# A change to a kernel

A Trainium2 kernel in raw Bass. Each change is traced through the code before it is run; then its result is given, and at the end why.

## The reference

~~~python
import numpy as np
import jax
import jax.numpy as jnp
def _softmax(x, axis=-1):
    return jax.nn.softmax(x, axis=axis)
def _gelu(x):
    return jax.nn.gelu(x, approximate=True)
def _silu(x):
    return jax.nn.silu(x)
def _sigmoid(x):
    return jax.nn.sigmoid(x)
def _layernorm(x, axis=-1, eps=1e-5):
    m = jnp.mean(x, axis=axis, keepdims=True)
    v = jnp.var(x, axis=axis, keepdims=True)
    return (x - m) / jnp.sqrt(v + eps)
def _scatter_add(tgt, idx, src, axis=0):
    return tgt.at[idx].add(src)
def _segment_sum(src, seg, n):
    return jax.ops.segment_sum(src, seg, n)
kernel_name = 'mk_adj_resnorm_d1_adj_64_16c427'
def setup_inputs(seed: int = 0):
    np.random.seed(seed)
    _w = jnp.asarray
    def _rec_inputs():
        import jax
        import jax.numpy as jnp
        _gk = jax.random.key(seed)
        x = -9.806e-05 + 1 * jax.random.normal(jax.random.fold_in(_gk, 1), (8192, 64), jnp.float32)
        _a = jax.random.bernoulli(jax.random.fold_in(_gk, 2), 0.00195312, (8192, 8192))
        _a = jnp.logical_or(_a, jnp.swapaxes(_a, -1, -2))
        _a = jnp.logical_or(_a, jnp.eye(8192, dtype=bool))
        _af = _a.astype(jnp.float32)
        adj = _af
        return x, adj
    x, adj = _rec_inputs()
    def _L0_gnn_setup():
        import jax, jax.numpy as jnp
        import numpy as np
        N, D_IN, D_OUT = (8192, 64, 64)
        MAX_NEIGH = 100
        DECAY = 0.5
        key = jax.random.key(seed)
        k1, k2, k3, k4 = jax.random.split(key, 4)
        stdv = 1.0 / np.sqrt(D_OUT)
        inputs = {'input': jax.random.normal(k1, (N, D_IN), dtype=jnp.float32), 'adj': jax.random.randint(k2, (N, N), 0, 2).astype(jnp.float32), 'weight': jax.random.uniform(k3, (D_IN, D_OUT), minval=-stdv, maxval=stdv, dtype=jnp.float32), 'bias': jax.random.uniform(k4, (D_OUT,), minval=-stdv, maxval=stdv, dtype=jnp.float32)}
        return inputs
    _L0_gnn_all = _L0_gnn_setup()
    _L0_gnn_in = {k: v for k, v in _L0_gnn_all.items() if k in ('weight', 'bias', )}
    del _L0_gnn_all
    return {
        "x": x,
        "adj": adj,
        "L0_gnn_weight": _L0_gnn_in["weight"],
        "L0_gnn_bias": _L0_gnn_in["bias"],
    }
def reference(x, adj, L0_gnn_weight, L0_gnn_bias):
    import jax
    import jax.numpy as jnp
    def _L0_gnn_ref(input, adj, weight, bias):
        import jax, jax.numpy as jnp
        import numpy as np
        N, D_IN, D_OUT = (8192, 64, 64)
        MAX_NEIGH = 100
        DECAY = 0.5
        support = input @ weight
        mask = (adj != 0).astype(support.dtype)
        rank = jnp.cumsum(mask, axis=1)
        deg = rank[:, -1:]
        k = jnp.minimum(deg, float(MAX_NEIGH))
        pos = rank - (deg - k)
        w = mask * jnp.where(pos > 0, DECAY ** (k - pos), 0.0)
        out = w @ support + bias
        return out
    x = _layernorm(x + _L0_gnn_ref(x, adj, L0_gnn_weight, L0_gnn_bias), axis=-1)
    return x
_drawn_inputs = setup_inputs
def setup_inputs(seed=0):
    import zlib
    import numpy as np
    out = dict(_drawn_inputs(seed))
    spreads = {}
    factors = {}
    for name, (base, spread) in spreads.items():
        noise = np.random.default_rng([zlib.crc32(name.encode()), seed]).standard_normal(out[name].shape)
        drawn = base * np.exp(spread * noise) if base else spread * noise
        out[name] = jnp.asarray(drawn.astype(out[name].dtype))
    for name, factor in factors.items():
        out[name] = (out[name] * factor).astype(out[name].dtype)
    return out
~~~

## The kernel

This version passes the check below.

~~~python
def bass_decayed_graph_layernorm(nc, x_columns, adj_blocks, weight, bias, out):
    from contextlib import ExitStack
    from concourse import mybir
    fp32, bf16, fp16 = mybir.dt.float32, mybir.dt.bfloat16, mybir.dt.float16
    u16, i32 = mybir.dt.uint16, mybir.dt.int32
    ALU = mybir.AluOpType
    ACT = mybir.ActivationFunctionType
    AX = mybir.AxisListType
    P = 128
    D, N = x_columns.shape
    GROUPS, BLOCKS, ROWS = adj_blocks.shape[1], adj_blocks.shape[3], adj_blocks.shape[4]
    CHAINS = 2
    CS = range(CHAINS)
    SLABS = N // (ROWS * CHAINS)
    PAIRS = N // P // 2
    STEPS = SLABS * PAIRS
    BANK = 512
    HALVES = ROWS // BANK
    TILES = ROWS // P
    HI, LO, OVER = 0, 1, 2
    UNITS = 8
    MASKS = {HI: 8, LO: 6}
    X_BUFFERS = 2
    AHEAD = [3, 2, 1, 1]
    TWO = 2
    X_LOAD, X_MASK = 6, 12
    WTS = 4
    ADD_X, TURN = 2, (3, 4)
    NORM_FIRST, NORM_LAST = (6, 8), (8, 10)
    PARTS = 2
    assert PARTS * D == P
    MAX_NEIGH = 100
    OWN = 128
    START = OWN - MAX_NEIGH
    SMALL = 127 - MAX_NEIGH
    TOP = 14
    BIAS, MANTISSA = 127, 23
    EPS = 1e-5
    HALF = N // 2
    PREP = BANK // D
    PREPS = N // P // PREP
    LEFT = 2 * PAIRS
    ADDED, TURNED, STATS, MOMENTS, VAR, CENTRED, SCALED = range(1, 8)
    NORM = SCALED
    with ExitStack() as ctx:
        def sb(name, shape, dt):
            return ctx.enter_context(nc.sbuf_tensor(name, shape, dt))
        def pb(name, shape, dt):
            return ctx.enter_context(nc.psum_tensor(name, shape, dt))
        def sem(name):
            return ctx.enter_context(nc.semaphore(name))
        adj_ring = [sb(f"adj_ring{r}", [P, CHAINS, ROWS], fp32) for r in range(UNITS)]
        mask = {b: [sb(f"mask_{name}{i}", [P, CHAINS, ROWS], bf16) for i in range(MASKS[b])]
                for b, name in ((HI, "hi"), (LO, "lo"))}
        left_adj = sb("left_adj", [LEFT, CHAINS, ROWS], fp32)
        left = [sb(f"left{i}", [P, CHAINS, ROWS], bf16) for i in range(X_BUFFERS)]
        wts = [[sb(f"wts{c}_{i}", [P, ROWS], bf16) for i in range(WTS)] for c in CS]
        x_cols = sb("x_cols", [P, HALF], fp32)
        x_left = sb("x_left", [P, LEFT], fp32)
        w_sb = sb("w_sb", [P, D], fp32)
        sup_first = sb("sup_first", [P, PREP * D], fp32)
        largest = sb("largest", [P, PREPS], fp32)
        largest_row = sb("largest_row", [P, 1], fp32)
        exponent = sb("exponent", [1, 4], fp32)
        scales = sb("scales", [P, 3], fp32)
        ident = sb("ident", [P, P], fp32)
        ones_f = sb("ones_f", [1, P], fp32)
        but_first = sb("but_first", [1, P], fp32)
        support = sb("support", [P, PAIRS, 2, PARTS, D], fp16)
        sup_left = sb("sup_left", [P, PARTS, D], fp16)
        count_hi = sb("count_hi", [P, P], bf16)
        count_lo = sb("count_lo", [P, P], bf16)
        count_all = sb("count_all", [P, P], bf16)
        count_left = sb("count_left", [P, P], bf16)
        bias_sb = sb("bias_sb", [P, 1], fp32)
        sums = [sb(f"sums{c}", [P, ROWS], fp32) for c in CS]
        y = [sb(f"y{c}", [P, TILES, D], fp32) for c in CS]
        halves = [sb(f"halves{c}", [P, TILES, 6], fp32) for c in CS]
        moments = [sb(f"moments{c}", [P, TILES, 2], fp32) for c in CS]
        var = [sb(f"var{c}", [P, TILES], fp32) for c in CS]
        inv = [sb(f"inv{c}", [P, TILES], fp32) for c in CS]
        minus_half = sb("minus_half", [P, TILES], fp32)
        result = [sb(f"result{c}", [P, TILES, D], fp32) for c in CS]
        count = [pb(f"count{c}", [P, ROWS], fp32) for c in CS]
        acc = [pb(f"acc{c}", [P, ROWS], fp32) for c in CS]
        prep_bank = [t[:, h * BANK:(h + 1) * BANK] for t in count + acc for h in range(HALVES)]
        turned, spread_scales = count[0][0:1, 0:P], count[0][:, P:P + 3]
        left_bank = count[0][0:LEFT, 2 * P:2 * P + D]
        prep_steps = [(quarter, b) for first in (0, 1) for b in (LO, HI) for quarter in (first, first + 2)]
        def of_step(s, part):
            quarter, b = prep_steps[s]
            return support[:, quarter * PREP:(quarter + 1) * PREP, b, part, :]
        def unscaled(s):
            return (prep_bank[s] if s else sup_first[:, :]).rearrange("p (t d) -> p t d", d=D)
        def up_scale(s):
            return scales[:, 2:3] if prep_steps[s][1] == LO else scales[:, 0:1]
        const_steps = sem("const_steps")
        consts_made = sem("consts_made")
        w_loaded = sem("w_loaded")
        cols_loaded = [sem(f"cols_loaded{h}") for h in range(2)]
        bias_loaded = sem("bias_loaded")
        x_left_made = sem("x_left_made")
        sup_summed = sem("sup_summed")
        left_summed = sem("left_summed")
        first_copied = sem("first_copied")
        scale_steps = sem("scale_steps")
        largest_found = sem("largest_found")
        turned_made = sem("turned_made")
        scales_spread = sem("scales_spread")
        scales_made = sem("scales_made")
        sup_upper = sem("sup_upper")
        sup_lower = sem("sup_lower")
        adj_loaded = [sem(f"adj_loaded{r}") for r in range(UNITS)]
        left_loaded = sem("left_loaded")
        mask_ready = {HI: sem("hi_ready"), LO: sem("lo_ready")}
        left_ready = sem("left_ready")
        carried = [sem(f"carried{c}") for c in CS]
        row_saved = [sem(f"row_saved{i}") for i in range(MASKS[HI])]
        counted = [sem(f"counted{c}") for c in CS]
        wts_ready = [sem(f"wts_ready{c}") for c in CS]
        summed = [sem(f"summed{c}") for c in CS]
        sums_copied = [sem(f"sums_copied{c}") for c in CS]
        freed = [sem(f"freed{c}") for c in CS]
        turns_made = [sem(f"turns_made{c}") for c in CS]
        norm_steps = [sem(f"norm_steps{c}") for c in CS]
        inverted = [sem(f"inverted{c}") for c in CS]
        stored = [sem(f"stored{c}") for c in CS]
        stored_last = [sem(f"stored_last{c}") for c in CS]
        evictions = []
        for i in range(STEPS):
            evictions += [(LO, i), (HI, i)]
            if i > 0 and i % PAIRS == 0:
                evictions.append((OVER, i // PAIRS - 1))
        evictions.append((OVER, SLABS - 1))
        number = {what: e for e, what in enumerate(evictions)}
        def turning(e):
            b, i = evictions[e]
            return i % PAIRS if b == LO and i >= PAIRS and i % PAIRS in TURN else None
        def chains_of(e):
            return [c for c in CS if TURN[c] != turning(e)] + [c for c in CS if TURN[c] == turning(e)]
        carries = []
        for i in range(STEPS):
            carries.append(i)
            if i > 0 and i % PAIRS == 0:
                carries.append((OVER, i // PAIRS - 1))
        carries.append((OVER, SLABS - 1))
        carry_number = {what: k for k, what in enumerate(carries)}
        units = [(HI, 0), (HI, 1)]
        for i in range(STEPS):
            units += [(LO, i), (HI, i + TWO)]
        def compared_by(i):
            return min(len(units), 2 * (i + AHEAD[min(i // PAIRS, SLABS - 1)]) + 4)
        def loads_by(u):
            pieces = sum(3 if units[k] in FIRST else 1 for k in range(u % UNITS, u + 1, UNITS))
            return pieces * 16
        FIRST = [(HI, 0), (HI, 1)]
        def rows_of(b, i):
            return slice(0, 1 if i >= STEPS else P)
        def x_of(slab, c):
            part, first = divmod((c * SLABS + slab) * ROWS, HALF)
            return slice(part * D, (part + 1) * D), slice(first, first + ROWS)
        by_chain = adj_blocks.rearrange("(c s) g p b r -> (s g p) b c r", c=CHAINS)
        block = ctx.enter_context(nc.Block())
        @block.sync
        def _(sp):
            def load(u):
                b, i = units[u]
                slab, n = divmod(i, PAIRS)
                group, block = divmod(2 * n + (b == LO), BLOCKS)
                if u >= UNITS:
                    was, before = units[u - UNITS]
                    sp.wait_ge(mask_ready[was], before + 1)
                tile, loaded = adj_ring[u % UNITS], adj_loaded[u % UNITS]
                first = (slab * GROUPS + group) * P
                if (b, i) in FIRST:
                    cut = 16
                    sp.dma_start(tile[cut:P, :, :], by_chain[cut - 1:P - 1, block, :, :]).then_inc(loaded, 16)
                    sp.dma_start(tile[1:cut, :, :], by_chain[0:cut - 1, block, :, :]).then_inc(loaded, 16)
                    sp.dma_start(tile[0:1, :, :], by_chain[P - 1:P, block, :, :]).then_inc(loaded, 16)
                else:
                    rows = rows_of(b, i)
                    first -= b == HI
                    sp.dma_start(tile[rows, :, :], by_chain[first:first + rows.stop, block, :, :])\
                      .then_inc(loaded, 16)
            def load_left(slab):
                if slab > 0:
                    sp.wait_ge(left_ready, slab)
                for b, p in ((HI, P - 1), (LO, 0)):
                    for c in CS:
                        sp.dma_start(left_adj[b * PAIRS:(b + 1) * PAIRS, c, :],
                                     adj_blocks[c * SLABS + slab, :, p, b::2, :])\
                          .then_inc(left_loaded, 16)
            for h in range(2):
                sp.dma_start(w_sb[h * D:(h + 1) * D, :], weight).then_inc(w_loaded, 16)
            sp.dma_start(x_cols[0:D, :], x_columns[:, 0:HALF]).then_inc(cols_loaded[0], 16)
            for u in range(UNITS):
                load(u)
            sp.dma_start(bias_sb[D:P, :], bias.rearrange("(d a) -> d a", a=1))\
              .then_inc(bias_loaded, 16)
            for u in range(UNITS, len(units)):
                load(u)
                if u % (2 * PAIRS) == 2 * X_LOAD:
                    load_left(u // (2 * PAIRS))
            for c in CS:
                sp.wait_ge(norm_steps[c], SLABS * NORM)
                sp.dma_start(out[c * SLABS + SLABS - 1, :, :, :], result[c][:, :, :])\
                  .then_inc(stored_last[c], 16)
            for c in CS:
                sp.wait_ge(stored[c], (SLABS - 1) * 16)
                sp.wait_ge(stored_last[c], 16)
        @block.gpsimd
        def _(pool):
            def step(made):
                made.then_inc(const_steps, 1)
            for t in (count_hi, count_lo, count_left):
                step(pool.memset(t[:, :], 0.0))
            step(pool.memset(count_all[:, :], -1.0))
            step(pool.memset(ident[:, :], 0.0))
            step(pool.memset(x_left[:, :], 0.0))
            step(pool.memset(but_first[:, :], 1.0))
            pool.wait_ge(const_steps, 7)
            for t, behind in ((count_hi, 1), (count_lo, 0)):
                step(pool.affine_select(out=t[:, :], in_=t[:, :], compare_op=ALU.is_ge, fill=-1.0,
                                        base=behind, pattern=[[1, P]], channel_multiplier=-1))
            pool.wait_ge(const_steps, 9)
            for t, behind in ((count_hi, 1), (count_lo, 0)):
                step(pool.affine_select(out=t[:, :], in_=t[:, :], compare_op=ALU.not_equal,
                                        fill=float(OWN), base=-behind, pattern=[[-1, P]],
                                        channel_multiplier=1))
            pool.wait_ge(const_steps, 11)
            pool.memset(count_hi[0:1, :], -1.0).then_inc(consts_made, 1)
            pool.memset(count_lo[:, 0:1], 1.0 / OWN).then_inc(consts_made, 1)
            pool.memset(count_all[:, 0:1], 1.0 / OWN).then_inc(consts_made, 1)
            pool.memset(but_first[0:1, 0:1], 0.0).then_inc(consts_made, 1)
            pool.affine_select(out=ident[:, :], in_=ident[:, :], compare_op=ALU.not_equal, fill=1.0,
                               base=0, pattern=[[-1, P]], channel_multiplier=1).then_inc(consts_made, 1)
            pool.memset(ones_f[:, :], 1.0).then_inc(consts_made, 1)
            pool.memset(minus_half[:, :], -0.5).then_inc(consts_made, 1)
            pool.memset(bias_sb[0:D, :], 0.0).then_inc(consts_made, 1)
            pool.memset(sup_left[:, :, :], 0.0).then_inc(consts_made, 1)
            pool.wait_ge(consts_made, 9)
            for h in range(2):
                pool.wait_ge(cols_loaded[h], 16)
                if h > 0:
                    pool.wait_ge(x_left_made, h)
                pool.tensor_copy(x_left[h * D:(h + 1) * D, h * PAIRS:(h + 1) * PAIRS]
                                 .rearrange("d (k a) -> d k a", a=2),
                                 x_cols[h * D:(h + 1) * D, :]
                                 .rearrange("d (k a) -> d k a", a=2 * P)[:, :, ::2 * P - 1])\
                    .then_inc(x_left_made, 1)
            pool.wait_ge(x_left_made, 2)
            by_block = count_left[:, 0:LEFT].rearrange("p (k a) -> p k a", a=2)
            steps = 11
            for a, skip, row, value in ((1, 0, PAIRS - 1, OWN + 1.0), (1, 0, LEFT + PAIRS - 1, -1.0),
                                        (0, 0, 2 * PAIRS - 1, OWN + 1.0), (0, 0, LEFT + PAIRS, -1.0),
                                        (0, 1, PAIRS, 1.0)):
                at = by_block[:, skip:PAIRS, a]
                step(pool.affine_select(out=at, in_=at, compare_op=ALU.not_equal, fill=value,
                                        base=skip - row, pattern=[[1, PAIRS - skip]],
                                        channel_multiplier=1))
                steps += 1
                pool.wait_ge(const_steps, steps)
            for t in left:
                pool.memset(t[96:P, :, :], 0.0).then_inc(consts_made, 1)
            pool.wait_ge(consts_made, 11)
            def invert(slab, c):
                pool.wait_ge(norm_steps[c], slab * NORM + VAR)
                pool.tensor_tensor(inv[c][:, :], var[c][:, :], minus_half[:, :], ALU.pow)\
                    .then_inc(inverted[c], 1)
            def store(slab, c):
                pool.wait_ge(norm_steps[c], slab * NORM + SCALED)
                pool.dma_start(out[c * SLABS + slab, :, :, :], result[c][:, :, :])\
                    .then_inc(stored[c], 16)
            def save_row(i):
                slab, n = divmod(i, PAIRS)
                if n == 0 and slab >= X_BUFFERS:
                    for c in CS:
                        pool.wait_ge(counted[c], number[OVER, slab - X_BUFFERS] + 1)
                for c in CS:
                    pool.wait_ge(carried[c], carry_number[i] + 1)
                pool.dma_start(left[slab % X_BUFFERS][LEFT + n:LEFT + n + 1, :, :],
                               mask[HI][i % MASKS[HI]][0:1, :, :]).then_inc(row_saved[i % MASKS[HI]], 16)
            for i in range(STEPS):
                slab, n = divmod(i, PAIRS)
                save_row(i)
                for c in CS:
                    if slab > 0 and n == NORM_FIRST[c]:
                        invert(slab - 1, c)
                    if slab > 0 and n == NORM_LAST[c]:
                        store(slab - 1, c)
            for c in CS:
                invert(SLABS - 1, c)
        @block.scalar
        def _(act):
            act.dma_start(x_cols[D:P, :], x_columns[:, HALF:N]).then_inc(cols_loaded[1], 16)
            act.wait_ge(sup_summed, 1)
            act.activation(sup_first[:, :], prep_bank[0], ACT.Copy).then_inc(first_copied, 1)
            act.wait_ge(scales_made, 1)
            act.activation(of_step(0, 0), unscaled(0), ACT.Copy, scale=up_scale(0)).then_inc(sup_upper, 1)
            act.wait_ge(left_summed, 1)
            act.wait_ge(consts_made, 9)
            act.activation(sup_left[0:LEFT, 0, :], left_bank, ACT.Copy, scale=scales[0:LEFT, 0:1])\
               .then_inc(sup_upper, 1)
            for s in range(1, PREPS):
                act.activation(of_step(s, 0), unscaled(s), ACT.Copy, scale=up_scale(s)).then_inc(sup_upper, 1)
            def weigh(e, c):
                b, i = evictions[e]
                act.wait_ge(counted[c], e + 1)
                if b == HI and i > 1 and i % PAIRS == 1:
                    act.wait_ge(freed[c], i // PAIRS)
                act.activation(wts[c][e % WTS][:, :].bitcast(u16), count[c][:, :], ACT.Relu,
                               scale=float(OWN)).then_inc(wts_ready[c], 1)
            def copy_sums(slab, c):
                act.wait_ge(summed[c], slab + 1)
                if slab > 0:
                    act.wait_ge(turns_made[c], slab)
                else:
                    act.wait_ge(bias_loaded, 16)
                act.activation(sums[c][:, :], acc[c][:, :], ACT.Identity, bias=bias_sb[:, 0:1],
                               scale=scales[:, 1:2]).then_inc(sums_copied[c], 1)
            for e, (b, i) in enumerate(evictions):
                for c in chains_of(e):
                    weigh(e, c)
                if b == LO and i > 1 and i % PAIRS == 1:
                    for c in CS:
                        copy_sums(i // PAIRS - 1, c)
            for c in CS:
                copy_sums(SLABS - 1, c)
        @block.vector
        def _(dve):
            def compare(u):
                b, i = units[u]
                k, rows = i % MASKS[b], rows_of(b, i)
                if i >= MASKS[b]:
                    for c in CS:
                        dve.wait_ge(counted[c], number[b, i - MASKS[b]] + 1)
                    if b == HI:
                        dve.wait_ge(row_saved[k], (i // MASKS[b]) * 16)
                dve.wait_ge(adj_loaded[u % UNITS], loads_by(u))
                dve.tensor_scalar(mask[b][k][rows, :, :], adj_ring[u % UNITS][rows, :, :], 0.0, None,
                                  ALU.not_equal).then_inc(mask_ready[b], 1)
            def compare_left(slab):
                dve.wait_ge(left_loaded, (slab + 1) * 64)
                if slab >= X_BUFFERS:
                    for c in CS:
                        dve.wait_ge(counted[c], number[OVER, slab - X_BUFFERS] + 1)
                dve.tensor_scalar(left[slab % X_BUFFERS][0:LEFT, :, :], left_adj[:, :, :], 0.0, None,
                                  ALU.not_equal).then_inc(left_ready, 1)
            def carry(i, c):
                slab, n = divmod(i, PAIRS)
                row = mask[HI][i % MASKS[HI]][0:1, c, :]
                own = mask[HI][(i + TWO) % MASKS[HI]][0:1, c, :]
                dve.wait_ge(mask_ready[HI], i + TWO + 1)
                if n == 0:
                    dve.tensor_scalar(row, own, float(START), None, ALU.add).then_inc(carried[c], 1)
                else:
                    e = number[LO, i - 1]
                    dve.wait_ge(wts_ready[c], e + 1)
                    dve.tensor_tensor(row, wts[c][e % WTS][0:1, :].bitcast(u16), own, ALU.add)\
                       .then_inc(carried[c], 1)
            def carry_last(slab, c):
                e = number[LO, (slab + 1) * PAIRS - 1]
                dve.wait_ge(wts_ready[c], e + 1)
                dve.wait_ge(consts_made, 11)
                dve.tensor_copy(left[slab % X_BUFFERS][96:97, c, :], wts[c][e % WTS][0:1, :].bitcast(u16))\
                   .then_inc(carried[c], 1)
            def find_largest(s):
                dve.wait_ge(sup_summed, s + 1)
                if s == 0:
                    dve.wait_ge(first_copied, 1)
                dve.tensor_reduce(largest[:, s:s + 1], unscaled(s), AX.XY, ALU.max,
                                  apply_absolute_value=True).then_inc(scale_steps, 1)
            def find_scales():
                dve.wait_ge(scale_steps, PREPS)
                dve.tensor_reduce(largest_row[:, :], largest[:, :], AX.X, ALU.max).then_inc(largest_found, 1)
                dve.wait_ge(turned_made, 1)
                dve.tensor_reduce(exponent[:, 0:1], turned, AX.X, ALU.max).then_inc(scale_steps, 1)
                dve.wait_ge(scale_steps, PREPS + 1)
                bits = exponent[:, :].bitcast(i32)
                dve.tensor_scalar(bits[:, 1:2], bits[:, 0:1], 255 << MANTISSA, None, ALU.bitwise_and)\
                   .then_inc(scale_steps, 1)
                dve.wait_ge(scale_steps, PREPS + 2)
                least = TOP << MANTISSA
                dve.tensor_scalar(bits[:, 3:4], bits[:, 1:2], float(least), float((SMALL - TOP) << MANTISSA),
                                  ALU.max, ALU.add).then_inc(scale_steps, 1)
                dve.wait_ge(scale_steps, PREPS + 3)
                dve.tensor_scalar(bits[:, 2:3], bits[:, 3:4], -1.0,
                                  float((2 * BIAS + SMALL) << MANTISSA), ALU.mult, ALU.add)\
                   .then_inc(scale_steps, 1)
                dve.wait_ge(scales_spread, 1)
                dve.tensor_copy(scales[:, :], spread_scales).then_inc(scales_made, 1)
            def lower(s):
                dve.wait_ge(sup_upper, s + 1 if s == 0 else s + 2)
                dve.scalar_tensor_tensor(out=of_step(s, 1), in0=unscaled(s), scalar=up_scale(s),
                                         in1=of_step(s, 0), op0=ALU.mult, op1=ALU.subtract)\
                   .then_inc(sup_lower, 1)
            def lower_left():
                dve.wait_ge(sup_upper, 2)
                dve.scalar_tensor_tensor(out=sup_left[0:LEFT, 1, :], in0=left_bank, scalar=scales[0:LEFT, 0:1],
                                         in1=sup_left[0:LEFT, 0, :], op0=ALU.mult, op1=ALU.subtract)\
                   .then_inc(sup_lower, 1)
            def add_x(slab, c):
                rows, cols = x_of(slab, c)
                dve.wait_ge(sums_copied[c], slab + 1)
                dve.tensor_tensor(sums[c][rows, :], sums[c][rows, :], x_cols[rows, cols], ALU.add)\
                   .then_inc(norm_steps[c], 1)
            def take_turned(slab, c):
                dve.wait_ge(turns_made[c], slab + 1)
                dve.tensor_reduce(y[c][:, :, :],
                                  count[c][:, :].rearrange("p (t s d) -> p t d s", s=PARTS, d=D), AX.X, ALU.add)\
                   .then_inc(norm_steps[c], 1)
            def norm_first(slab, c):
                dve.wait_ge(norm_steps[c], slab * NORM + TURNED)
                for t in range(TILES):
                    now = dve.bn_stats(halves[c][:, t, :], y[c][:, t, :])
                now.then_inc(norm_steps[c], 1)
                dve.wait_ge(norm_steps[c], slab * NORM + STATS)
                for t in range(TILES):
                    now = dve.bn_aggr(moments[c][:, t, :], halves[c][:, t, :])
                now.then_inc(norm_steps[c], 1)
                dve.wait_ge(norm_steps[c], slab * NORM + MOMENTS)
                dve.tensor_scalar(var[c][:, :], moments[c][:, :, 1], EPS, None, ALU.add)\
                   .then_inc(norm_steps[c], 1)
            def norm_last(slab, c):
                dve.wait_ge(norm_steps[c], slab * NORM + VAR)
                dve.tensor_tensor(y[c][:, :, :], y[c][:, :, :],
                                  moments[c][:, :, 0:1].broadcast_to([P, TILES, D]), ALU.subtract)\
                   .then_inc(norm_steps[c], 1)
                dve.wait_ge(norm_steps[c], slab * NORM + CENTRED)
                dve.wait_ge(inverted[c], slab + 1)
                if slab > 0:
                    dve.wait_ge(stored[c], slab * 16)
                dve.tensor_tensor(result[c][:, :, :], y[c][:, :, :],
                                  inv[c][:, :].rearrange("p (t a) -> p t a", a=1).broadcast_to([P, TILES, D]),
                                  ALU.mult).then_inc(norm_steps[c], 1)
            done = 0
            for s in range(PREPS):
                if s % 2 == 0:
                    compare(done)
                    done += 1
                find_largest(s)
            find_scales()
            lower(0)
            lower_left()
            for s in range(1, PREPS):
                lower(s)
            while done < compared_by(0):
                compare(done)
                done += 1
            for i in range(STEPS):
                slab, n = divmod(i, PAIRS)
                for c in CS:
                    carry(i, c)
                    if done < compared_by(i + 1):
                        compare(done)
                        done += 1
                if n == X_MASK:
                    compare_left(slab)
                for c in CS:
                    if slab > 0 and n == 0:
                        carry_last(slab - 1, c)
                    if slab > 0 and n == ADD_X:
                        add_x(slab - 1, c)
                    if slab > 0 and n == TURN[c]:
                        take_turned(slab - 1, c)
                    if slab > 0 and n == NORM_FIRST[c]:
                        norm_first(slab - 1, c)
                    if slab > 0 and n == NORM_LAST[c]:
                        norm_last(slab - 1, c)
            for c in CS:
                carry_last(SLABS - 1, c)
            for c in CS:
                add_x(SLABS - 1, c)
            for c in CS:
                take_turned(SLABS - 1, c)
            for c in CS:
                norm_first(SLABS - 1, c)
            for c in CS:
                norm_last(SLABS - 1, c)
        @block.tensor
        def _(pe):
            mm = nc.tensor.matmul
            def halves_of(t):
                return [t[:, h * BANK:(h + 1) * BANK] for h in range(HALVES)]
            pe.wait_ge(w_loaded, 32)
            for h in range(2):
                pe.wait_ge(cols_loaded[h], 16)
            for s in range(0, PREPS, 2):
                for t in range(PREP):
                    for now in (s, s + 1):
                        quarter, b = prep_steps[now]
                        part, tile = divmod(N // P - 1 - 2 * (quarter * PREP + t) - b, HALF // P)
                        part = slice(part * D, (part + 1) * D)
                        last = mm(prep_bank[now][:, t * D:(t + 1) * D], x_cols[part, tile * P:(tile + 1) * P],
                                  w_sb[part, :], start=True, stop=True)
                        if t == PREP - 1:
                            last.then_inc(sup_summed, 1)
            pe.wait_ge(x_left_made, 2)
            pe.wait_ge(first_copied, 1)
            pe.wait_ge(consts_made, 9)
            mm(left_bank, x_left[:, :], w_sb[:, :], start=True, stop=True).then_inc(left_summed, 1)
            pe.wait_ge(largest_found, 1)
            nc.tensor.transpose(turned, largest_row[:, :], ident[:, :]).then_inc(turned_made, 1)
            pe.wait_ge(scale_steps, PREPS + 4)
            mm(spread_scales[:, 0:2], ones_f[:, :], exponent[:, 2:4], start=True, stop=True)
            mm(spread_scales[:, 2:3], but_first[:, :], exponent[:, 2:3], start=True, stop=True)\
                .then_inc(scales_spread, 1)
            def count_pair(i, c, b):
                hi, lo = mask[HI][i % MASKS[HI]], mask[LO][i % MASKS[LO]]
                counts = halves_of(count[c])
                if b == LO:
                    pe.wait_ge(mask_ready[LO], i + 1)
                    for h in range(HALVES):
                        mm(counts[h], count_lo[:, :], lo[:, c, h * BANK:(h + 1) * BANK],
                           start=True, stop=False)
                    pe.wait_ge(mask_ready[HI], i + 1)
                    pe.wait_ge(carried[c], carry_number[i] + 1)
                for h in range(HALVES):
                    now = mm(counts[h], (count_all if b == LO else count_hi)[:, :],
                             hi[:, c, h * BANK:(h + 1) * BANK], start=b == HI, stop=True)
                now.then_inc(counted[c], 1)
            def count_left_over(slab, c):
                pe.wait_ge(left_ready, slab + 1)
                pe.wait_ge(carried[c], carry_number[OVER, slab] + 1)
                if c == 0:
                    for k in range(MASKS[HI]):
                        pe.wait_ge(row_saved[k], len(range(k, (slab + 1) * PAIRS, MASKS[HI])) * 16)
                counts = halves_of(count[c])
                for h in range(HALVES):
                    now = mm(counts[h], count_left[:, :], left[slab % X_BUFFERS][:, c, h * BANK:(h + 1) * BANK],
                             start=True, stop=True)
                now.then_inc(counted[c], 1)
            def add_up(e, c):
                b, i = evictions[e]
                slab, n = (i, PAIRS) if b == OVER else divmod(i, PAIRS)
                if e == 0:
                    pe.wait_ge(sup_lower, PREPS + 1)
                first, last = b == LO and n == 0, b == OVER
                if first and slab > 0:
                    pe.wait_ge(sums_copied[c], slab)
                sup = sup_left[:, :, :] if b == OVER else support[:, n, b, :, :]
                sums_of = halves_of(acc[c])
                for h in range(HALVES):
                    now = mm(sums_of[h], sup.rearrange("p s d -> p (s d)"),
                             wts[c][e % WTS][:, h * BANK:(h + 1) * BANK],
                             start=first, stop=last, skip_group_check=True)
                if last:
                    now.then_inc(summed[c], 1)
                if first and slab > 0:
                    now.then_inc(freed[c], 1)
            def turn_sums(slab, c):
                pe.wait_ge(norm_steps[c], slab * NORM + ADDED)
                for t in range(TILES):
                    now = nc.tensor.transpose(count[c][:, t * P:(t + 1) * P], sums[c][:, t * P:(t + 1) * P],
                                              ident[:, :])
                now.then_inc(turns_made[c], 1)
            def added_after(e):
                b, i = evictions[e]
                if b == OVER:
                    return [] if i < SLABS - 1 else [e - 1]
                if i < PAIRS:
                    return [e - 1] if e > 0 else []
                slab, n = divmod(i, PAIRS)
                if (b, n) == (HI, 0):
                    return []
                if (b, n) == (HI, 1):
                    return [number[LO, i - 1], number[HI, i - 1], number[LO, i]]
                return [e - 1]
            pe.wait_ge(sup_lower, 5)
            for e, (b, i) in enumerate(evictions):
                slab, n = divmod(i, PAIRS)
                for c in CS:
                    if TURN[c] == turning(e):
                        pe.wait_ge(wts_ready[c], e)
                        turn_sums(slab - 1, c)
                for c in chains_of(e):
                    if e > 0:
                        pe.wait_ge(wts_ready[c], e)
                    if TURN[c] == turning(e):
                        pe.wait_ge(norm_steps[c], (slab - 1) * NORM + TURNED)
                    if b == OVER:
                        count_left_over(i, c)
                    else:
                        count_pair(i, c, b)
                    for k in added_after(e):
                        add_up(k, c)
            last = len(evictions) - 1
            for c in CS:
                pe.wait_ge(wts_ready[c], last + 1)
                add_up(last, c)
            for c in CS:
                turn_sums(SLABS - 1, c)
def kernel(**inputs):
    import concourse.bacc as bacc
    import numpy as np
    from concourse import mybir
    from concourse.bass_utils import run_bass_kernel_spmd
    P, GROUP, ROWS = 128, 4, 1024
    x, adj = np.asarray(inputs["x"]), np.asarray(inputs["adj"])
    n = x.shape[0]
    adj_blocks = adj.T.reshape(n // (P * GROUP), GROUP, P, n // ROWS, ROWS)[::-1, ::-1].transpose(3, 0, 2, 1, 4)
    laid_out = {
        "x_columns": x.T,
        "adj_blocks": adj_blocks,
        "weight": np.asarray(inputs["L0_gnn_weight"]),
        "bias": np.asarray(inputs["L0_gnn_bias"]),
    }
    nc = bacc.Bacc("TRN2", target_bir_lowering=False, num_devices=1)
    arrays, args = {}, []
    for name, a in laid_out.items():
        a = np.ascontiguousarray(a)
        arrays[f"in_{name}"] = a
        args.append(nc.dram_tensor(f"in_{name}", a.shape, mybir.dt.from_np(a.dtype), kind="ExternalInput").ap())
    out_shape = (n // ROWS, P, ROWS // P, x.shape[1])
    args.append(nc.dram_tensor("out_0", out_shape, mybir.dt.float32, kind="ExternalOutput").ap())
    bass_decayed_graph_layernorm(nc, *args)
    out = run_bass_kernel_spmd(nc, [arrays], core_ids=[0]).results[0]["out_0"]
    return np.ascontiguousarray(out.transpose(0, 2, 1, 3)).reshape(x.shape)
~~~

## The check

Each version is built for the chip and then run in the instruction-level simulator with its race detector on. The run must end, and the outputs must be finite and agree with the reference within bounds. A version can fail by a data race, a semaphore race, a deadlock, NaN or inf, wrong values, a read of memory that it has not written, or a refusal by the build. The simulator fills memory that was never written with NaN and refuses most reads of bytes that still belong to an earlier tile.

## Change 1, to the kernel above

~~~diff
--- before.py
+++ after.py
@@ -52,8 +52,9 @@
         adj_ring = [sb(f"adj_ring{r}", [P, CHAINS, ROWS], fp32) for r in range(UNITS)]
         mask = {b: [sb(f"mask_{name}{i}", [P, CHAINS, ROWS], bf16) for i in range(MASKS[b])]
                 for b, name in ((HI, "hi"), (LO, "lo"))}
-        left_adj = sb("left_adj", [LEFT, CHAINS, ROWS], fp32)
-        left = [sb(f"left{i}", [P, CHAINS, ROWS], bf16) for i in range(X_BUFFERS)]
+        left_adj = sb("left_adj", [P, ROWS], fp32)
+        left = [sb(f"left{i}", [P, ROWS], bf16) for i in range(X_BUFFERS)]
+        rows = [sb(f"rows{i}", [P, CHAINS, ROWS], bf16) for i in range(X_BUFFERS)]
         wts = [[sb(f"wts{c}_{i}", [P, ROWS], bf16) for i in range(WTS)] for c in CS]
         x_cols = sb("x_cols", [P, HALF], fp32)
         x_left = sb("x_left", [P, LEFT], fp32)
@@ -71,7 +72,8 @@
         count_hi = sb("count_hi", [P, P], bf16)
         count_lo = sb("count_lo", [P, P], bf16)
         count_all = sb("count_all", [P, P], bf16)
-        count_left = sb("count_left", [P, P], bf16)
+        count_left = [sb(f"count_left{c}", [P, P], bf16) for c in CS]
+        count_rows = sb("count_rows", [P, P], bf16)
         bias_sb = sb("bias_sb", [P, 1], fp32)
         sums = [sb(f"sums{c}", [P, ROWS], fp32) for c in CS]
         y = [sb(f"y{c}", [P, TILES, D], fp32) for c in CS]
@@ -185,11 +187,12 @@
             def load_left(slab):
                 if slab > 0:
                     sp.wait_ge(left_ready, slab)
-                for b, p in ((HI, P - 1), (LO, 0)):
-                    for c in CS:
-                        sp.dma_start(left_adj[b * PAIRS:(b + 1) * PAIRS, c, :],
-                                     adj_blocks[c * SLABS + slab, :, p, b::2, :])\
-                          .then_inc(left_loaded, 16)
+                for c in CS:
+                    for k in range(2):
+                        for b, p in ((HI, P - 1), (LO, 0)):
+                            sp.dma_start(left_adj[4 * c + 2 * k + b::8, :],
+                                         adj_blocks[c * SLABS + slab, :, p, 2 * k + b, :])\
+                              .then_inc(left_loaded, 16)
             for h in range(2):
                 sp.dma_start(w_sb[h * D:(h + 1) * D, :], weight).then_inc(w_loaded, 16)
             sp.dma_start(x_cols[0:D, :], x_columns[:, 0:HALF]).then_inc(cols_loaded[0], 16)
@@ -212,22 +215,22 @@
         def _(pool):
             def step(made):
                 made.then_inc(const_steps, 1)
-            for t in (count_hi, count_lo, count_left):
+            for t in [count_hi, count_lo] + count_left:
                 step(pool.memset(t[:, :], 0.0))
             step(pool.memset(count_all[:, :], -1.0))
             step(pool.memset(ident[:, :], 0.0))
             step(pool.memset(x_left[:, :], 0.0))
             step(pool.memset(but_first[:, :], 1.0))
-            pool.wait_ge(const_steps, 7)
+            pool.wait_ge(const_steps, 8)
             for t, behind in ((count_hi, 1), (count_lo, 0)):
                 step(pool.affine_select(out=t[:, :], in_=t[:, :], compare_op=ALU.is_ge, fill=-1.0,
                                         base=behind, pattern=[[1, P]], channel_multiplier=-1))
-            pool.wait_ge(const_steps, 9)
+            pool.wait_ge(const_steps, 10)
             for t, behind in ((count_hi, 1), (count_lo, 0)):
                 step(pool.affine_select(out=t[:, :], in_=t[:, :], compare_op=ALU.not_equal,
                                         fill=float(OWN), base=-behind, pattern=[[-1, P]],
                                         channel_multiplier=1))
-            pool.wait_ge(const_steps, 11)
+            pool.wait_ge(const_steps, 12)
             pool.memset(count_hi[0:1, :], -1.0).then_inc(consts_made, 1)
             pool.memset(count_lo[:, 0:1], 1.0 / OWN).then_inc(consts_made, 1)
             pool.memset(count_all[:, 0:1], 1.0 / OWN).then_inc(consts_made, 1)
@@ -249,19 +252,31 @@
                                  .rearrange("d (k a) -> d k a", a=2 * P)[:, :, ::2 * P - 1])\
                     .then_inc(x_left_made, 1)
             pool.wait_ge(x_left_made, 2)
-            by_block = count_left[:, 0:LEFT].rearrange("p (k a) -> p k a", a=2)
-            steps = 11
-            for a, skip, row, value in ((1, 0, PAIRS - 1, OWN + 1.0), (1, 0, LEFT + PAIRS - 1, -1.0),
-                                        (0, 0, 2 * PAIRS - 1, OWN + 1.0), (0, 0, LEFT + PAIRS, -1.0),
-                                        (0, 1, PAIRS, 1.0)):
-                at = by_block[:, skip:PAIRS, a]
+            step(pool.memset(count_rows[:, :], 0.0))
+            steps = 13
+            pool.wait_ge(const_steps, steps)
+            def fill(at, value, base, pattern):
                 step(pool.affine_select(out=at, in_=at, compare_op=ALU.not_equal, fill=value,
-                                        base=skip - row, pattern=[[1, PAIRS - skip]],
-                                        channel_multiplier=1))
+                                        base=base, pattern=pattern, channel_multiplier=1))
+            def by_block(t, a):
+                return t[:, 0:LEFT].rearrange("p (k a) -> p k a", a=a)
+            for c in CS:
+                own = by_block(count_left[c], 4)
+                fill(own, OWN + 1.0, 5 - P - 4 * c, [[8, GROUPS], [1, 4]])
                 steps += 1
                 pool.wait_ge(const_steps, steps)
-            for t in left:
-                pool.memset(t[96:P, :, :], 0.0).then_inc(consts_made, 1)
+                fill(own[:, 1:GROUPS, 0], 1.0, 8 - P - 4 * c, [[8, GROUPS - 1]])
+                steps += 1
+                pool.wait_ge(const_steps, steps)
+                fill(own[:, :, 2], 1.0, 6 - P - 4 * c, [[8, GROUPS]])
+                steps += 1
+                pool.wait_ge(const_steps, steps)
+            for a, row in ((1, PAIRS - 1), (0, PAIRS)):
+                fill(by_block(count_rows, 2)[:, :, a], -1.0, -row, [[1, PAIRS]])
+                steps += 1
+                pool.wait_ge(const_steps, steps)
+            for t in rows:
+                pool.memset(t[:, :, :], 0.0).then_inc(consts_made, 1)
             pool.wait_ge(consts_made, 11)
             def invert(slab, c):
                 pool.wait_ge(norm_steps[c], slab * NORM + VAR)
@@ -278,7 +293,7 @@
                         pool.wait_ge(counted[c], number[OVER, slab - X_BUFFERS] + 1)
                 for c in CS:
                     pool.wait_ge(carried[c], carry_number[i] + 1)
-                pool.dma_start(left[slab % X_BUFFERS][LEFT + n:LEFT + n + 1, :, :],
+                pool.dma_start(rows[slab % X_BUFFERS][n:n + 1, :, :],
                                mask[HI][i % MASKS[HI]][0:1, :, :]).then_inc(row_saved[i % MASKS[HI]], 16)
             for i in range(STEPS):
                 slab, n = divmod(i, PAIRS)
@@ -340,11 +355,11 @@
                 dve.tensor_scalar(mask[b][k][rows, :, :], adj_ring[u % UNITS][rows, :, :], 0.0, None,
                                   ALU.not_equal).then_inc(mask_ready[b], 1)
             def compare_left(slab):
-                dve.wait_ge(left_loaded, (slab + 1) * 64)
+                dve.wait_ge(left_loaded, (slab + 1) * 128)
                 if slab >= X_BUFFERS:
                     for c in CS:
                         dve.wait_ge(counted[c], number[OVER, slab - X_BUFFERS] + 1)
-                dve.tensor_scalar(left[slab % X_BUFFERS][0:LEFT, :, :], left_adj[:, :, :], 0.0, None,
+                dve.tensor_scalar(left[slab % X_BUFFERS][:, :], left_adj[:, :], 0.0, None,
                                   ALU.not_equal).then_inc(left_ready, 1)
             def carry(i, c):
                 slab, n = divmod(i, PAIRS)
@@ -362,7 +377,7 @@
                 e = number[LO, (slab + 1) * PAIRS - 1]
                 dve.wait_ge(wts_ready[c], e + 1)
                 dve.wait_ge(consts_made, 11)
-                dve.tensor_copy(left[slab % X_BUFFERS][96:97, c, :], wts[c][e % WTS][0:1, :].bitcast(u16))\
+                dve.tensor_copy(rows[slab % X_BUFFERS][PAIRS:PAIRS + 1, c, :], wts[c][e % WTS][0:1, :].bitcast(u16))\
                    .then_inc(carried[c], 1)
             def find_largest(s):
                 dve.wait_ge(sup_summed, s + 1)
@@ -527,8 +542,10 @@
                         pe.wait_ge(row_saved[k], len(range(k, (slab + 1) * PAIRS, MASKS[HI])) * 16)
                 counts = halves_of(count[c])
                 for h in range(HALVES):
-                    now = mm(counts[h], count_left[:, :], left[slab % X_BUFFERS][:, c, h * BANK:(h + 1) * BANK],
-                             start=True, stop=True)
+                    mm(counts[h], count_left[c][:, :], left[slab % X_BUFFERS][:, h * BANK:(h + 1) * BANK],
+                       start=True, stop=False)
+                    now = mm(counts[h], count_rows[:, :], rows[slab % X_BUFFERS][:, c, h * BANK:(h + 1) * BANK],
+                             start=False, stop=True)
                 now.then_inc(counted[c], 1)
             def add_up(e, c):
                 b, i = evictions[e]
~~~

### Trace

1. The diff, hunk by hunk.
   - Allocations: `left_adj` goes from [64, 2, 1024] to [128, 1024] fp32, `left` from [128, 2, 1024] to [128, 1024] bf16. New are `rows` (two, [128, 2, 1024] bf16), `count_left` as a list of two, and `count_rows`.
   - `load_left`: eight DMAs per slab with partition step 8, on `left_loaded`.
   - Pool constants: one more memset, so waits of 8, 10, 12; a `count_rows` memset; new `affine_select` fills; whole-tile memsets of `rows`.
   - `save_row`: the target is `rows[...][n:n+1]`.
   - `compare_left`: waits for 128 per slab and covers all partitions.
   - `carry_last`: writes partition 32 of `rows`.
   - `count_left_over`: two matmuls per bank.

2. Space, per partition in bytes. The large tiles are ring 65536, masks 57344, left_adj 4096, left 4096, rows 8192, wts 16384, x_cols 16384: 172032. Then x_left and w_sb 512, sup_first 2048, four small tiles 64, ident and two rows of ones 1536, support 16384, sup_left 256, six count tiles 1536, bias 4: 194372. Then sums 8192, y 4096, halves 384, moments 128, var/inv/minus_half 160, result 4096: 211428. The Trainium skill's SBUF page gives 224 KiB less 16 KiB, about 208 KiB. About 1.5 KiB remains, and padding of the few tiny tiles adds about 100 bytes. It fits, and growth is only 512 bytes.

3. Does the name `rows` collide? `load`, `compare` and `add_x` each assign their own local `rows`, and none of them needs the list. `save_row`, `carry_last` and `count_left_over` assign no `rows`, so they see the list. No outer line rebinds it.

4. Loads. GROUPS is 16, BLOCKS 4, PAIRS 32, SLABS 4. `left_adj[4 * c + 2 * k + b::8, :]` starts at 0..7 and has 16 partitions each, ending at 120..127. The source `adj_blocks[.., :, p, 2 * k + b, :]` is [16, 1024], so the shapes match. The eight starts cover all 128 partitions exactly once. Block j of group g in chain c lands on partition q = 8g + 4c + j. With 2n + b = 4g + j, HI takes j = 0, 2 with p = 127 and LO takes j = 1, 3 with p = 0, as the old `b::2` did.

5. Is the partition step of 8 legal? The compute-engine rule of a one-row step in dim 0 does not concern a DMA. The skill's DMA page warns about later dims stepping partitions; here dim 0 alone steps them, and the other dim is a contiguous 1024. The Trainium skill does not say in so many words that dim 0 may step 8. The eight writes touch disjoint partitions, so nothing overlaps unless bounding ranges are compared.

6. Semaphore arithmetic for the loads. Eight DMAs of 16 give 128. Slab 0 waits for 128, slab 1 for 256, slab 3 for 512. `load_left(1)` first waits for `left_ready` 1, so no later increment can fill an earlier wait. Triggers are u = 24, 88, 152, 216, all below 258. The consumer is at n = 12 and SP does not depend on a later compare. No cycle appears.

7. Pool steps: memsets of hi, lo, left0, left1, all, ident, x_left, but_first are 8, and the wait is 8. Two selects reach 10, two more 12. The `count_rows` memset makes 13, and `steps = 13` is waited for. Each chain adds three waited fills (16, 19), then two for `count_rows` (21). `consts_made` is 9 before and gets two from `rows`: 11, as waited for.

8. Are the 129 weights at the right places? A fill happens where base + pattern + partition is 0. The old tile put `OWN + 1` in column 2k + 1 at HI pair n = 31 - k and in column 2k at LO pair 31 - k. A column m = 4K + A means k = 2K + A//2, so n = 31 - 2K - A//2 and g = 15 - K. For A = 0, 1, 2, 3 the block j is 3, 2, 1, 0, so q = 123 + 4c - 8K - A. The base 5 - 128 - 4c = -123 - 4c with pattern [8, 16], [1, 4] gives exactly that. First: K = 0, A = 0, c = 1 gives 127. Last: K = 15, A = 3, c = 0 gives 0.

9. The 1.0 weights: the old ones sat in even columns at HI pair n + 1 with k >= 1. For A = 0, K >= 1: pair 32 - 2K, g = 16 - K, j = 0, q = 128 + 4c - 8K. The slice starts at K = 1, so with K' = K - 1 q = 120 + 4c - 8K', and base 8 - P - 4c is -120 - 4c. For A = 2: pair 31 - 2K, g = 15 - K, j = 2, q = 122 + 4c - 8K, and base 6 - P - 4c is -122 - 4c. Both agree. They never hit a 129 cell of the same column (123 - 8K and 121 - 8K for c = 0). Cells of the other chain keep the memset zero, while `left` there is a finite 0 or 1.

10. `count_rows`: the old -1 sat at saved row 31 - k for odd columns and 32 - k for even. The new pairs (1, 31) and (0, 32) place it at p = 31 - k and 32 - k. `rows` stores pair n at partition n and the last carry at `PAIRS` = 32. The same sum is formed.

11. Who writes every byte of `rows` before PE reads it? The memset fills all 128 partitions. Pool waits for `consts_made` 11 before the first `save_row`, and DVE waits for 11 before its copy. PE waits for `carried[c]` of that copy and, for c = 0, every `row_saved`; for OVER, `chains_of` yields 0 then 1, so chain 1 is behind those waits. The final weight fills complete before Pool issues the `rows` memsets, and so are ordered through the same chain.

12. Reuse in slab 2: `save_row` at n = 0 waits for both chains' `counted` of OVER 0. DVE's `compare_left(2)` waits for the same, and `carry_last(2)` comes later on DVE. PE's reads of `left`, now shared by both chains in full, are covered because both `c` are waited for.

13. The DVE copy goes from partition 0 to partition 32 with one SBUF input, and 32 is a quadrant start. `left_adj[:, :]` to `left[:, :]` has matching [128, 1024] shapes.

14. PE: per bank, `start=True, stop=False` and then `start=False, stop=True`. The skill's PSUM page says the first clears the bank's bits and sets those of its columns, so the second adds. Both write M = 128 and 512 columns, and the other half is another bank. `counted` rides on the last matmul, and matmuls complete in order. All operands are bf16, with the carried rows at the same bf16 values as before, so the fp32 sum is unchanged.

15. Weighing: no fault was found. The riskiest new access is the DMA write `left_adj[4 * c + 2 * k + b::8, :]`, closed by `dve.wait_ge(left_loaded, (slab + 1) * 128)` and by the disjoint cover of step 4. Its partition step and the modest space margin are the remaining doubts. The forecast is a pass.

Verdict before the run: it passes the check (chance of passing: 87 in 100).

### Result

The version passed the check. It also gave the right result on a Trainium2 chip.

## Why change 1 passed

A near version failed with a data race:

~~~text
RaceCondition: Serialization hazard (Pool instruction with Q7 core 0 writing SBUF partitions 64-79 then Pool instruction with Q7 core 4 writing SBUF partitions 64-79): the earlier instruction is Pool instruction #28 and engine Pool is only synchronized with Pool instructions through #27 when the current instruction issues; two Q7 cores both reading, or both writing, the same 16 SBUF partitions at the same time can corrupt data and hang the Pool engine (seen on trn2 hardware). Make the Pool engine wait for the earlier instruction's completion before it issues the current one.
Earlier instruction:
[cut]
~~~

From that version to this one:

~~~diff
--- before.py
+++ after.py
@@ -252,4 +252,5 @@
                                  .rearrange("d (k a) -> d k a", a=2 * P)[:, :, ::2 * P - 1])\
                     .then_inc(x_left_made, 1)
+            pool.wait_ge(x_left_made, 2)
             step(pool.memset(count_rows[:, :], 0.0))
             steps = 13
~~~

Change 1 puts `pool.memset(count_rows[:, :], 0.0)` into the Pool stream just after the two copies into `x_left`. The second copy's operand is `x_left[h * D:(h + 1) * D, ...]` with h = 1. It starts at partition 64, and cores are counted from the operand's start, so core 0 writes partitions 64-79. The memset starts at partition 0, so core 4 writes 64-79.

The bytes differ, but the partitions are the same. The rule, as the message states it, is that two Q7 cores must not both write the same 16 partitions at once. The Trainium skill's GPSIMD page adds that consecutive Pool instructions are not a barrier between the cores.

`pool.wait_ge(x_left_made, 2)` keeps them apart, because each copy increments `x_left_made` on completion. The near version lacks only that line. Its message names core 0, then core 4, writing 64-79, with Pool synchronized only through #27 when #28 is the earlier instruction. The message is cut before the operands, but the code settles them: core 0 writes partitions 64-79 only in an instruction whose operand starts at 64, which is the second copy alone, and the next Pool compute instruction is the memset.

Between the two copies there is no such overlap: the first writes partitions 0-63 and the second 64-127. The other Pool compute operands here start at partition 0.

The trace in hindsight. The forecast was right, but no step examined the Pool core overlap. Step 7 counted the new memset's semaphore without naming its neighbour, the copy starting at partition 64, or `pool.wait_ge(x_left_made, 2)`.

Step 6 is false in "Triggers are u = 24, 88, 152, 216". With `X_LOAD` = 6 the test is `u % (2 * PAIRS) == 12`, so u = 12, 76, 140, 204. All are below 258, so its finding stands.

Steps 8 to 10 carry the values and recount correctly, as does the space total of 211428 bytes in step 2; its padding figure is a guess. The pass settles the doubts on space and on the partition step of 8, the latter on the chip too.

To carry over. When a Pool compute instruction is inserted beside one whose operand starts at another partition, map both to Q7 cores from their own start partitions and find the completion wait between them, even if they touch different tensors.
